# A change to a kernel

A Trainium2 kernel in raw Bass. Each change is traced through the code before it is run; then its result is given, and at the end why.

## The inputs

From the reference program:

~~~python
kernel_name = 'mk_seq_preln_d2_jaxref_r4_53f6dd'
~~~

The reference program's inputs, by name, type and shape:

~~~text
L0_attn_x: float32 [4, 1024, 256]
L0_attn_ln_w: float32 [256]
L0_attn_ln_b: float32 [256]
L0_attn_Wi: float32 [64, 256]
L0_attn_bi: float32 [64]
L0_attn_Wf: float32 [64, 256]
L0_attn_bf: float32 [64]
L0_attn_Wz: float32 [64, 256]
L0_attn_bz: float32 [64]
L0_attn_Wo: float32 [64, 256]
L0_attn_bo: float32 [64]
L0_attn_Wp: float32 [256, 64]
L0_attn_bp: float32 [256]
L0_ffn_w12: float32 [8, 1024, 256]
L0_ffn_w3: float32 [8, 256, 512]
L0_ffn_gate_w: float32 [8, 256]
L1_attn_Q: float32 [64, 256, 16]
L1_attn_K: float32 [64, 256, 16]
L1_attn_V: float32 [64, 256, 16]
L1_attn_W: float32 [256, 64, 16]
L1_ffn_gate_w: bfloat16 [32, 256]
L1_ffn_bias: float32 [32]
L1_ffn_W1: bfloat16 [32, 256, 128]
L1_ffn_W3: bfloat16 [32, 256, 128]
L1_ffn_W2: bfloat16 [32, 128, 256]
L1_ffn_sw1: bfloat16 [128, 256]
L1_ffn_sw3: bfloat16 [128, 256]
L1_ffn_sw2: bfloat16 [256, 128]
~~~

## The kernel

This version passes the check below. Parts that the changes do not touch are left out, as marked.

~~~python
from contextlib import ExitStack
import concourse.bass as bass
from concourse import mybir
F32 = mybir.dt.float32
F32R = mybir.dt.float32r
BF16 = mybir.dt.bfloat16
I32 = mybir.dt.int32
U32 = mybir.dt.uint32
ALU = mybir.AluOpType
ACT = mybir.ActivationFunctionType
AX_X = mybir.AxisListType.X
P = 128
EPS = 1e-5
BIG = -1e30
class Steps:
    def __init__(self, eng, sem):
        self.eng, self.sem, self.base, self.n, self.i, self.per = eng, sem, 0, 0, None, 0
    def loop(self, i, rounds, per):
        assert self.i is None
        self.base += self.n
        self.n, self.i, self.rounds, self.per = 0, i, rounds, per
    def end(self):
        assert self.n == self.per, (self.n, self.per)
        self.base += self.rounds * self.per
        self.n, self.i = 0, None
    def done(self, ins):
        ins.then_inc(self.sem, 1)
        self.n += 1
    def sync(self):
        at = self.base + self.n
        self.eng.wait_ge(self.sem, at if self.i is None else self.i * self.per + at)
def network(nc, x_in, ln_w, ln_b, Wi, bi, Wf, bf, Wz, bz, Wo, bo, Wp, bp, w12, w3, gate0,
            Q, K, V, W, gate1, bias1, W1, W3, W2, sw1, sw3, sw2, out, last_stage=4):
    B, S, D = x_in.shape
    T = B * S
    NT = T // P
    KD = D // P
    N = Wi.shape[0]
    E0, H0 = w12.shape[0], w3.shape[2]
    K0 = 2
    DQ, _, NH = Q.shape
# ... lines 42 to 44 left out
    G = 4
    GT = G * P
    NG = T // GT
    KH = H0 // P
    HT = 2 * H0 // P
    REGION = T + P
    TILES0 = T * K0 // P + E0
    BIGSLOT = 1 << 20
    NPAIR = NH // 2
    QT = S // P
    NC2 = S // 512
    ATT_SCALE = (DQ / D) / DQ
    Z_SCALE = (DQ / D) ** 0.5 * (D / DQ) ** 0.5 / NH
    x_tiles = x_in.rearrange("b (i p) d -> p (b i) d", p=P)
    out_tiles = out.rearrange("b (i p) d -> p (b i) d", p=P)
    routed0 = nc.dram_tensor("routed0", (E0 * REGION, D), F32).ap()
    expert0 = nc.dram_tensor("expert0", (TILES0 * P, D), F32).ap()
    routed1 = nc.dram_tensor("routed1", (E1 * C1, D), F32).ap()
    expert1 = nc.dram_tensor("expert1", (E1 * C1, D), F32).ap()
    with ExitStack() as ctx:
        def sb(name, shape, dt=F32):
            return ctx.enter_context(nc.sbuf_tensor(name, shape, dt))
        def sem(name):
            return ctx.enter_context(nc.semaphore(name))
        X = sb("X", [P, NT, D])
# ... lines 70 to 84 left out
        ctx.enter_context(nc.sbuf_tensor("arena", [P, arena_size], F32))
        at = [arena_at]
        def place(name, shape, dt=F32):
            n = 2 if dt == BF16 else 4
            for s in shape[1:]:
                n *= s
            t = nc.alloc_sbuf_tensor_at(name, shape, dt, offset=at[0])
            at[0] += (n + 31) // 32 * 32
            assert at[0] <= arena_at + 4 * arena_size, (name, at[0] - arena_at - 4 * arena_size)
            return t
        PS = ctx.enter_context(nc.psum_tensor("PS", [P, 8, 512], F32))
# ... lines 96 to 162 left out
        BLOCKS = [(c, j) for c in range(NC2) for j in range(4 * (c + 1))]
        CHUNKS = [(t, c) for t in range(QT) for c in range(t // 4 + 1)]
        PBUF = 4
        at[0] = arena_at
        c_wqk = [place(f"c_wqk{n}", [P, KD, NH, P], F32R) for n in ("_hi", "_lo")]
# ... lines 168 to 170 left out
        c_st = [[place(f"c_st{n}_{h}", [P, KD, P], F32R) for n in ("_hi", "_lo")] for h in range(2)]
# ... lines 172 to 177 left out
        c_q1 = [place(f"c_q1_{h}", [P, S], F32R) for h in range(2)]
        c_k1 = [place(f"c_k1_{h}", [P, S], F32R) for h in range(2)]
        c_q2 = [place(f"c_q2_{h}", [P, S], F32R) for h in range(2)]
        c_k2 = [place(f"c_k2_{h}", [P, S], F32R) for h in range(2)]
        c_v = place("c_v", [P, QT, NH * DQ])
        c_vh = [place(f"c_vh_{h}", [P, QT, DQ]) for h in range(2)]
        c_p = place("c_p", [P, PBUF, 512])
        c_den = [place(f"c_den_{c}", [P, 512]) for c in range(NC2)]
# ... lines 186 to 247 left out
        s_pool = sem("pool_steps")
        s_pass = sem("wait_passed")
        s_aw = sem("a_weights_loaded")
        s_awt = sem("a_weights_transposed")
# ... lines 252 to 305 left out
        s_cwh = sem("c_weights_hi_ready")
        s_cwl = sem("c_weights_lo_ready")
        s_cset = sem("c_constants_made")
        s_cxn = sem("c_xn_ready")
        s_ctp = sem("c_xn_transposed")
        s_cxh = sem("c_xT_hi_ready")
        s_cxl = sem("c_xT_lo_ready")
        s_cw = sem("c_head_weights_staged")
        s_cqk = sem("c_qk_ready")
        s_cqs = sem("c_qk_hi_ready")
        s_cks = sem("c_qk_lo_ready")
        s_ck2 = sem("c_k2_ready")
        s_cv = sem("c_v_ready")
        s_cve = sem("c_v_taken")
        s_cvh = sem("c_head_v_staged")
        s_cS = sem("c_scores_ready")
        s_cmx = sem("c_max_ready")
        s_cmT = sem("c_max_transposed")
        s_cm = sem("c_max_rows_ready")
        s_cT = sem("c_scoresT_ready")
        s_cP = sem("c_probs_ready")
        s_cPu = sem("c_probs_multiplied")
        s_cPa = sem("c_probs_added")
        s_cD = sem("c_den_ready")
        s_cr = sem("c_den_inverted")
# ... lines 331 to 369 left out
        def tile_of(t, n):
            return X[:, bass.ds(t + n, 1), :].rearrange("p a d -> p (a d)")
        RSQRT_STEPS = 11
# ... lines 373 to 385 left out
        LN_STEPS = 2 * G + 1 + RSQRT_STEPS
        def group_statistics(dve, st, t, mul, add):
            for q in range(G):
                st.done(dve.bn_stats(stat[:, q, :], tile_of(t, q)))
            st.sync()
            dve.memset(rtmp[:, :], 0.0)
            for q in range(G):
                st.done(dve.bn_aggr(mv[:, q, :], stat[:, q, :]))
            st.sync()
            st.done(dve.tensor_scalar(var[:, :], mv[:, :, 1], mul, add, ALU.mult, ALU.add))
            st.sync()
            rsqrt(dve, st)
        def normalise_group(dve, st, t, mul, add, xn_ready):
            group_statistics(dve, st, t, mul, add)
            for q in range(G):
                dve.tensor_scalar(xn[:, q, :], tile_of(t, q), mv[:, q, 0:1], rstd[:, q:q + 1],
                                  ALU.subtract, ALU.mult).then_inc(xn_ready, 1)
        def transpose_group(pe, bank):
            for k in range(KD):
                for q in range(G):
                    ins = pe.transpose(PS[:, bank + k, q * P:(q + 1) * P], xn[:, q, k * P:(k + 1) * P], ident[:, :])
            return ins
        def finish_stage(eng, n):
            eng.drain().then_inc(stage_end, 1)
            eng.wait_ge(stage_end, 5 * n)
        def turns(r, heads, pairs, vs, xts):
            chunks = len(CHUNKS) // 2 + (1 if r == 0 else 0)
            return heads * chunks + pairs * (QT // 4) + vs * QT + xts * (S // GT)
        GP = 2 * S // GT
        E0P = E0 // 4
        @block.sync
        def _(sp):
# ... lines 418 to 455 left out
                finish_stage(sp, 2)
            if last_stage >= 3:
                sp.dma_start(c_qkraw[0:DQ, :, :], Q).then_inc(s_cl, 16)
                sp.dma_start(c_qkraw[DQ:2 * DQ, :, :], K).then_inc(s_cl, 16)
                sp.dma_start(c_vraw[:, :, :], V).then_inc(s_cl, 16)
                sp.dma_start(c_wraw[:, :, :, :], W.rearrange("(k p) v h -> p k v h", p=P)).then_inc(s_cl, 16)
                finish_stage(sp, 3)
            if last_stage >= 4:
                sp.dma_start(d_raw[:, 0, :], sw1).then_inc(s_dl, 16)
                sp.dma_start(d_raw[:, 1, :], sw3).then_inc(s_dl, 16)
                sp.dma_start(d_raw2[:, :, :], sw2.rearrange("(k p) i -> p k i", p=P)).then_inc(s_dl, 16)
                sp.dma_start(d_gwraw[:, :], gate1).then_inc(s_dl, 16)
                sp.dma_start(d_bias[:, :], bias1.rearrange("(a e) -> a e", a=1).broadcast_to([P, E1])).then_inc(s_dl, 16)
# ... lines 469 to 482 left out
                sp.wait_ge(s_out, 16 * NG)
            sp.wait_ge({1: s_x1, 2: s_x2}[last_stage], NT) if last_stage < 3 else None
            if last_stage < 4:
                for c in range(NG):
# ... lines 487 to 489 left out
        def _(pool):
# ... lines 491 to 535 left out
            if last_stage >= 3:
# ... lines 537 to 546 left out
                st.sync()
                pool.sem_inc(s_cset, 1)
                pool.wait_ge(s_cl, 16 * 4)
                with pool.Fori(0, NH) as h:
                    pool.wait_ge(s_cstf, h + 1)
                    pool.sem_inc(s_pass, 1)
                    pool.tensor_copy(c_qkst[:, :], c_qkraw[:, :, bass.ds(h, 1)].rearrange("p d a -> p (d a)")).then_inc(s_cst, 1)
                    pool.tensor_copy(c_vst[:, :], c_vraw[:, :, bass.ds(h, 1)].rearrange("p d a -> p (d a)")).then_inc(s_cst, 1)
                with pool.Fori(0, NPAIR) as hp:
                    pool.wait_ge(s_cstf, hp + (NH + 1))
                    pool.sem_inc(s_pass, 1)
                    for h in range(2):
                        pool.tensor_copy(c_wst[:, :, h, :], c_wraw[:, :, :, bass.ds(hp * 2 + h, 1)].rearrange("p k v a -> p k (v a)")).then_inc(s_cst, 1)
                def stage_weights(head, h):
                    for n in range(2):
                        pool.tensor_copy(c_st[h][n][:, :, :], c_wqk[n][:, :, bass.ds(head, 1), :].rearrange("p k a c -> p k (a c)")).then_inc(s_cw, 1)
                def stage_v(head, h):
                    pool.tensor_copy(c_vh[h][:, :, :], c_v[:, :, bass.ds(head * DQ, DQ)]).then_inc(s_cvh, 1)
                def copy_k(H, h):
                    pool.wait_ge(s_cqs, H * 3 + 3)
                    pool.sem_inc(s_pass, 1)
                    pool.tensor_copy(c_k2[h][0:DQ, :], c_k1[h][0:DQ, :].bitcast(F32)).then_inc(s_ck2, 1)
                def head_adds(b, hp, h, nxt):
                    H = b * NH + hp * 2 + h
                    final = isinstance(hp, int) and hp == NPAIR - 1
                    for m, (c, j) in enumerate(BLOCKS):
                        off = max(0, j * P - c * 512)
                        pool.wait_ge(s_cP, H * len(BLOCKS) + (m + 3))
                        if j == 0:
                            pool.wait_ge(s_cD, H * NC2 + (c + 1))
                            pool.sem_inc(s_pass, 1)
                            pool.tensor_copy(c_den[c][:, :], c_p[:, m % PBUF, :]).then_inc(s_cPa, 1)
                        else:
                            pool.wait_ge(s_cPa, H * len(BLOCKS) + (m + PBUF))
                            pool.sem_inc(s_pass, 1)
                            pool.tensor_tensor(c_den[c][:, off:], c_den[c][:, off:], c_p[:, m % PBUF, 0:512 - off], ALU.add).then_inc(s_cPa, 1)
                        if m == 1 and not (final and h == 1):
                            pool.wait_ge(s_cPu, H * len(BLOCKS) + PBUF)
                            pool.sem_inc(s_pass, 1)
                            stage_v(hp * 2 + (h + 1), 1 - h)
                        if m == 2 and (nxt or not final):
                            pool.wait_ge(s_cqk, H + 1)
                            pool.sem_inc(s_pass, 1)
                            stage_weights(h if final else hp * 2 + (h + 2), h)
                        if m == 4 and (nxt or not (final and h == 1)):
                            copy_k(H + 1, 1 - h)
                def batch_adds(b, nxt):
                    def pair_adds(hp):
                        for h in range(2):
                            head_adds(b, hp, h, nxt)
                    pool.wait_ge(s_cve, b + 1)
                    pool.sem_inc(s_pass, 1)
                    stage_v(0, 0)
                    pair_adds(0)
                    with pool.Fori(0, NPAIR // 2 - 1) as i:
                        for n in range(2):
                            pair_adds(i * 2 + (n + 1))
                    pair_adds(NPAIR - 1)
                pool.wait_ge(s_cwl, 2 * NH)
                pool.sem_inc(s_pass, 1)
                for h in range(2):
                    stage_weights(h, h)
                pool.wait_ge(s_cset, 2)
                copy_k(0, 0)
                with pool.Fori(0, B - 1) as b:
                    batch_adds(b, True)
                batch_adds(B - 1, False)
                finish_stage(pool, 3)
            if last_stage >= 4:
                pool.wait_ge(s_dl, 16 * 5)
                pool.tensor_copy(d_rawf[:, :, :], d_raw[:, :, :]).then_inc(s_dcast, 1)
                pool.tensor_copy(d_raw2f[:, :, :], d_raw2[:, :, :]).then_inc(s_dcast, 1)
                pool.tensor_copy(d_gwf[:, :], d_gwraw[:, :]).then_inc(s_dcast, 1)
                pool.wait_ge(s_dz, 16 * (E1 * C1 // P))
                with pool.Fori(0, NG) as g:
                    pool.wait_ge(s_dslot, g + 1)
                    pool.sem_inc(s_pass, 1)
                    for q in range(G):
                        for k in range(K1):
                            pool.indirect_dma_start(
                                routed1, bass.IndirectOffsetOnAxis(ap=d_slot[:, q, k:k + 1], axis=0),
                                xn[:, q, :], None, bounds_check=E1 * C1 - 1, oob_is_err=False).then_inc(s_dscat, 16)
                    pool.wait_ge(s_dscat, g * (16 * G * K1) + 16 * G * K1)
                    pool.sem_inc(s_dxnf, 1)
# ... lines 631 to 649 left out
        def take_experts(act, e0):
            with act.Fori(0, E0P) as f:
                for k in range(KD):
                    act.wait_ge(s_btw, (e0 + f) * 3 + (1 + k))
                    act.activation(b_w12T[:, k, bass.ds((e0 + f) * (2 * H0), 2 * H0)],
                                   PS[:, 2 * k:2 * k + 2, :].rearrange("p a n -> p (a n)"), ACT.Copy).then_inc(s_bwe, 1)
                act.wait_ge(s_btw, (e0 + f) * 3 + 3)
                for k in range(KH):
                    act.activation(b_w3T[:, k, bass.ds((e0 + f) * D, D)], PS[:, 4 + k // 2, (k % 2) * D:(k % 2 + 1) * D],
                                   ACT.Copy).then_inc(s_bwe, 1)
        @block.scalar
        def _(act):
# ... lines 662 to 671 left out
            with act.Fori(0, B // 2) as p:
# ... lines 673 to 679 left out
                for g in range(4):
# ... lines 681 to 684 left out
                    act.activation(dst[:, :], src, fn, bias=a_hbo[:, 0:1] if g == 3 else a_bias[:, g:g + 1],
                                   scale=0.5 if g == 3 else 1.0).then_inc(s_agev, 1)
                act.wait_ge(s_ascan, p * 3 + 1)
                act.activation(a_fs[:, :], a_fs[:, :], ACT.Exp).then_inc(s_aexp, 1)
# ... lines 689 to 724 left out
            if last_stage >= 3:
# ... lines 726 to 732 left out
                with act.Fori(0, NPAIR) as hp:
                    act.wait_ge(s_cwt, hp + (2 * NH + 1))
                    act.activation(c_wo[:, bass.ds(hp, 1), :].rearrange("p a d -> p (a d)"), PS[:, 2, 0:D], ACT.Copy).then_inc(s_cwh, 1)
                act.wait_ge(s_cset, 2)
                def take_xT(batch, g):
                    for k in range(KD):
                        act.wait_ge(s_ctp, batch * (KD * S // GT) + (g * KD + k + 1))
                        act.activation(c_xT[0][:, k, g * GT:(g + 1) * GT], PS[:, 2 + k, :], ACT.Copy).then_inc(s_cxh, 1)
                def take_v(batch, heads, pairs):
                    for t in range(QT):
                        for a in range(2):
                            act.wait_ge(s_cv, batch * (2 * QT) + (t * 2 + a + 1))
                            act.activation(c_v[:, t, a * 512:(a + 1) * 512], PS[:, 2 + a, :], ACT.Copy).then_inc(s_turn[a], 1)
                    for a in range(2):
                        act.wait_ge(s_turn[a], turns(a, heads=heads, pairs=pairs, vs=batch + 1, xts=batch + 1) + 1)
                    act.sem_inc(s_cve, 1)
                def split_hi(H, h, part):
                    qk = PS[:, 0:2, :].rearrange("p a n -> p (a n)")
                    act.wait_ge(s_cqk, H + 1)
                    dst, src = ((c_q1[h][DQ:P, :], qk[0:DQ]), (c_q1[h][0:DQ, :], qk[0:DQ]), (c_k1[h][0:DQ, :], qk[DQ:P]))[part]
                    act.activation(dst, src, ACT.Copy).then_inc(s_cqs, 1)
                def head_exps(b, hp, h, nxt):
                    H = b * NH + hp * 2 + h
                    final = isinstance(hp, int) and hp == NPAIR - 1
                    for m, (c, j) in enumerate(BLOCKS):
                        off = max(0, j * P - c * 512)
                        skip = P if off == 512 - P else 0
                        act.wait_ge(s_cT, H * len(BLOCKS) + (m + 1))
                        act.wait_ge(s_cPu, H * len(BLOCKS) + (m + 1))
                        act.wait_ge(s_cPa, H * len(BLOCKS) + (m + 1))
                        act.activation(c_p[:, m % PBUF, 0:512 - off], PS[:, 4 + m % 2, skip:skip + 512 - off], ACT.Exp,
                                       scale=ATT_SCALE).then_inc(s_cP, 1)
                        if m < 3 and (nxt or not (final and h == 1)):
                            split_hi(H + 1, 1 - h, m)
                        if nxt and final and h == 0 and m in (3, 4):
                            if m == 3:
                                act.wait_ge(s_cqk, b * NH + NH)
                            take_xT(b + 1, m - 3)
                def batch_exps(b, nxt):
                    def pair_exps(hp):
                        for h in range(2):
                            head_exps(b, hp, h, nxt)
                    pair_exps(0)
                    with act.Fori(0, NPAIR // 2 - 1) as i:
                        for n in range(2):
                            pair_exps(i * 2 + (n + 1))
                    pair_exps(NPAIR - 1)
                    if nxt:
                        take_v(b + 1, b * NH + (NH + 1), b * NPAIR + (NPAIR - 1))
                for g in range(S // GT):
                    take_xT(0, g)
                take_v(0, 0, 0)
                for part in range(3):
                    split_hi(0, 0, part)
                with act.Fori(0, B - 1) as b:
                    batch_exps(b, True)
                batch_exps(B - 1, False)
                finish_stage(act, 3)
            if last_stage >= 4:
# ... lines 792 to 819 left out
        def _(dve):
# ... lines 821 to 991 left out
            if last_stage >= 3:
# ... lines 993 to 1000 left out
                with dve.Fori(0, NH) as h:
                    dve.wait_ge(s_cwh, h * 2 + 1)
                    ws = [w[:, :, bass.ds(h, 1), :].rearrange("p k a c -> p k (a c)") for w in c_wqk]
                    dve.tensor_tensor(ws[1], PS[:, 0, 0:KD * P].rearrange("p (k c) -> p k c", k=KD), ws[0].bitcast(F32),
                                      ALU.subtract).then_inc(s_cwl, 1)
                    dve.wait_ge(s_cwh, h * 2 + 2)
                    ws = [w[:, :, bass.ds(h * DQ, DQ)] for w in c_wv]
                    dve.tensor_tensor(ws[1], PS[:, 1, 0:KD * DQ].rearrange("p (k c) -> p k c", k=KD), ws[0].bitcast(F32),
                                      ALU.subtract).then_inc(s_cwl, 1)
                dve.wait_ge(s_cset, 1)
                dve.wait_ge(s_cwh, 2 * NH + NPAIR)
                for m in (c_maskq, c_maskk):
                    st.done(dve.tensor_scalar(m[:, :], m[:, :], BIG, None, ALU.mult))
# ... lines 1014 to 1021 left out
                def make_xn(batch, g):
                    if g:
                        dve.wait_ge(s_ctp, batch * (KD * S // GT) + g * KD)
                    for q in range(G):
                        t = batch * QT + (g * G + q)
                        dve.tensor_scalar(xn[:, q, :], tile_of(t, 0), c_mean[:, bass.ds(t, 1)], c_rstd[:, bass.ds(t, 1)],
                                          ALU.subtract, ALU.mult).then_inc(s_cxn, 1)
                def low_xT(batch, g):
                    for k in range(KD):
                        dve.wait_ge(s_cxh, batch * (KD * S // GT) + (g * KD + k + 1))
                        dve.tensor_tensor(c_xT[1][:, k, g * GT:(g + 1) * GT], PS[:, 2 + k, :],
                                          c_xT[0][:, k, g * GT:(g + 1) * GT].bitcast(F32), ALU.subtract).then_inc(s_turn[k], 1)
                def split_lo(H, h):
                    qk = PS[:, 0:2, :].rearrange("p a n -> p (a n)")
                    dve.wait_ge(s_cqs, H * 3 + 2)
                    dve.tensor_tensor(c_q2[h][0:DQ, :], qk[0:DQ], c_q1[h][0:DQ, :].bitcast(F32), ALU.subtract).then_inc(s_cks, 1)
                    dve.wait_ge(s_cqs, H * 3 + 3)
                    dve.tensor_tensor(c_k1[h][DQ:P, :], qk[DQ:P], c_k1[h][0:DQ, :].bitcast(F32), ALU.subtract).then_inc(s_cks, 1)
                def maximum(H, n):
                    t, c = CHUNKS[n]
                    w = min(512, (t + 1) * P - c * 512)
                    dst = c_max[:, t:t + 1] if t < QT // 2 else c_max2[:, c, t - QT // 2:t - QT // 2 + 1]
                    dve.wait_ge(s_cS, H * len(CHUNKS) + (n + 1))
                    dve.tensor_reduce(dst, PS[:, 2 + n % 2, 0:w], AX_X, ALU.max).then_inc(s_turn[n % 2], 1)
                def max_rows(H, h, used):
                    for r in range(2):
                        dve.wait_ge(s_turn[r], used[r] + 1)
                    dve.tensor_tensor(c_max[:, QT // 2:QT], c_max2[:, 0, :], c_max2[:, 1, :], ALU.max).then_inc(s_cmx, 1)
                    dve.wait_ge(s_cmT, H + 1)
                    dve.tensor_tensor(c_q2[h][DQ:DQ + QT, :].rearrange("p (t q) -> p t q", t=QT),
                                      PS[0:QT, 2:3, 0:P].broadcast_to([QT, QT, P]), c_block[:, :, :], ALU.mult).then_inc(s_turn[0], 1)
                    dve.wait_ge(s_turn[0], used[0] + 2)
                    dve.sem_inc(s_cm, 1)
                def normalise_y(H, h, c, yT):
                    dve.wait_ge(s_cD, H * NC2 + (c + 1 + NC2))
                    dve.wait_ge(s_cyn, H * (2 * NC2) + (2 * c + 2 * NC2))
                    dve.reciprocal(c_rden[:, :], PS[:, 6 + c, 256:512]).then_inc(s_cr, 1)
                    dve.wait_ge(s_cr, H * NC2 + (c + 1))
                    for a in range(2):
                        dst = yT[h * DQ:(h + 1) * DQ, c * 512:(c + 1) * 512].rearrange("p (n a q) -> p n a q", n=2, a=2)[:, :, a, :]
                        dve.tensor_tensor(dst, PS[a * DQ:(a + 1) * DQ, 6 + c, 0:256].rearrange("p (n q) -> p n q", n=2),
                                          c_rden[a * DQ:(a + 1) * DQ, :].rearrange("p (n q) -> p n q", n=2), ALU.mult).then_inc(s_cyn, 1)
                def add_z(b, pair):
                    for n in range(QT // 2):
                        dve.wait_ge(s_cz, pair * (QT // 2) + (n + 1))
                        x = X[:, bass.ds(b * QT + 2 * n, 2), :].rearrange("p a d -> p (a d)")
                        dve.scalar_tensor_tensor(x, PS[:, 2 + n % 2, :], Z_SCALE, x, ALU.mult, ALU.add).then_inc(s_turn[n % 2], 1)
                def head_steps(b, hp, h, nxt, first, par):
                    pair = b * NPAIR + hp
                    H = pair * 2 + h
# ... lines 1072 to 1095 left out
                    if zs:
                        add_z(b, pair - 1)
                def batch_steps(b, nxt):
                    def pair_steps(hp, first, par):
                        for h in range(2):
                            head_steps(b, hp, h, nxt, first, par)
                    pair_steps(0, True, 0)
                    with dve.Fori(0, NPAIR // 2 - 1) as i:
                        for n in range(2):
                            pair_steps(i * 2 + (n + 1), False, 1 - n)
                    pair_steps(NPAIR - 1, False, 1)
                    normalise_y(b * NH + (NH - 1), 1, 1, c_yT[1])
                    add_z(b, b * NPAIR + (NPAIR - 1))
# ... lines 1109 to 1240 left out
        def _(pe):
# ... lines 1242 to 1253 left out
            with pe.Fori(0, B // 2) as p:
# ... lines 1255 to 1273 left out
                for n in range(2 * QT):
# ... lines 1275 to 1279 left out
                    pe.matmul(PS[:, 4 + n % 2, 0:D], ones[b * N:b * N + 1, :], a_bp[b * N:b * N + 1, :],
                              start=False, stop=True).then_inc(s_ay, 1)
                pe.wait_ge(s_x1, p * (2 * QT) + 2 * QT)
            finish_stage(pe, 1)
            if last_stage >= 2:
# ... lines 1285 to 1306 left out
                pe.wait_ge(s_boh, NG + 1)
                pe.matmul(PS[:, 0, 0:E0], onesb[:, :], b_sum[:, :], start=True, stop=True).then_inc(s_bcnt, 1)
                pe.wait_ge(s_bplan, 2)
                pe.sem_inc(s_binf, 2)
# ... lines 1311 to 1340 left out
            if last_stage >= 3:
# ... lines 1342 to 1349 left out
                with pe.Fori(0, NH) as h:
# ... lines 1351 to 1358 left out
                    pe.sem_inc(s_cstf, 1)
                    pe.wait_ge(s_cwl, h * 2 + 2)
                    pe.wait_ge(s_cwh, h * 2 + 2)
                with pe.Fori(0, NPAIR) as hp:
                    pe.wait_ge(s_cst, hp * 2 + (2 * NH + 2))
                    for k in range(KD):
                        ins = pe.transpose(PS[:, 2, k * P:(k + 1) * P], c_wst[:, k, :, :].rearrange("p h v -> p (h v)"), ident[:, :])
                    ins.then_inc(s_cwt, 1)
                    pe.wait_ge(s_cwt, hp + (2 * NH + 1))
                    pe.sem_inc(s_cstf, 1)
                    pe.wait_ge(s_cwh, hp + (2 * NH + 1))
                pe.wait_ge(s_cset, 2)
                pe.sem_inc(s_pass, 1)
                parts = ((0, 0), (1, 0), (0, 1))
                def transpose_x(batch, g, use):
                    pe.wait_ge(s_cxn, batch * QT + (g + 1) * G)
                    for k in range(KD):
                        pe.wait_ge(s_turn[k], use[k] + (g + 1))
                        for q in range(G):
                            ins = pe.transpose(PS[:, 2 + k, q * P:(q + 1) * P], xn[:, q, k * P:(k + 1) * P], ident[:, :])
                        ins.then_inc(s_ctp, 1)
                def values(batch, use):
                    for t in range(QT):
                        for a in range(2):
                            pe.wait_ge(s_turn[a], use[a] + (t + 1))
                            for n, (x, w) in enumerate(parts):
                                for k in range(KD):
                                    ins = pe.matmul(PS[:, 2 + a, :], c_xT[x][:, k, t * P:(t + 1) * P], c_wv[w][:, k, a * 512:(a + 1) * 512],
                                                    start=(n == 0 and k == 0), stop=(n == 2 and k == KD - 1))
                            ins.then_inc(s_cv, 1)
                def project(H, h, c):
                    if c == 0:
                        pe.wait_ge(s_cw, H * 2 + 2)
                        if not (isinstance(H, int) and H == 0):
                            pe.wait_ge(s_cks, H * 2)
                    for n, (w, x) in enumerate(parts):
                        for k in range(KD):
                            ins = pe.matmul(PS[:, c, :], c_st[h][w][:, k, :], c_xT[x][:, k, c * 512:(c + 1) * 512],
                                            start=(n == 0 and k == 0), stop=(n == 2 and k == KD - 1))
                    if c == NC2 - 1:
                        ins.then_inc(s_cqk, 1)
                def scores(H, h, n, use):
                    t, c = CHUNKS[n]
                    w = min(512, (t + 1) * P - c * 512)
                    if n == 0:
                        pe.wait_ge(s_cks, H * 2 + 2)
                    last = (t + 1) * P <= (c + 1) * 512
                    pe.wait_ge(s_turn[n % 2], use[n % 2] + (n // 2 + 1))
                    ins = pe.matmul(PS[:, 2 + n % 2, 0:max(w, 256)], c_q1[h][:, t * P:(t + 1) * P], c_k1[h][:, c * 512:c * 512 + max(w, 256)],
                                    start=True, stop=not last)
                    if last:
                        ins = pe.matmul(PS[:, 2 + n % 2, w - P:w], identb[:, :], c_maskq[:, :], start=False, stop=True)
                    ins.then_inc(s_cS, 1)
                def transpose_max(H, use):
                    pe.wait_ge(s_cmx, H + 1)
                    pe.wait_ge(s_turn[0], use[0] + (len(CHUNKS) // 2 + 1))
                    pe.transpose(PS[0:QT, 2, 0:P], c_max[:, :], ident[:, :]).then_inc(s_cmT, 1)
                def scores_t(H, h, m):
                    c, j = BLOCKS[m]
                    off = max(0, j * P - c * 512)
                    skip = P if off == 512 - P else 0
                    q = slice(c * 512 + off - skip, (c + 1) * 512)
                    n = 512 - off + skip
                    diagonal = j * P >= c * 512
                    if m == 0:
                        pe.wait_ge(s_cm, H + 1)
                        pe.wait_ge(s_ck2, H + 1)
                    pe.wait_ge(s_cP, H * len(BLOCKS) + (m + 1))
                    pe.matmul(PS[:, 4 + m % 2, 0:n], c_k1[h][:, j * P:(j + 1) * P], c_q1[h][:, q], start=True, stop=False)
                    ins = pe.matmul(PS[:, 4 + m % 2, 0:n], c_k2[h][:, j * P:(j + 1) * P], c_q2[h][:, q], start=False, stop=not diagonal)
                    if diagonal:
                        ins = pe.matmul(PS[:, 4 + m % 2, skip:skip + P], identb[:, :], c_maskk[:, :], start=False, stop=True)
                    ins.then_inc(s_cT, 1)
                def outputs(H, h, m):
                    c, j = BLOCKS[m]
                    t0 = max(0, j - 4 * c)
                    p = c_p[:, m % PBUF, :].rearrange("p (n a q) -> p n a q", n=2, a=2)
                    if m == 0:
                        pe.wait_ge(s_cvh, H + 1)
                    pe.wait_ge(s_cP, H * len(BLOCKS) + (m + 3))
                    for a in range(2):
                        tiles = [t for t in (a, a + 2) if t >= t0]
                        if not tiles:
                            continue
                        first, n = (tiles[0] - t0), len(tiles)
                        if n == 2:
                            moving = p[:, :, first % 2, :]
                            dst = PS[a * DQ:(a + 1) * DQ, 6 + c, 0:256].rearrange("p (n q) -> p n q", n=2)
                        else:
                            moving = c_p[:, m % PBUF, first * P:(first + 1) * P]
                            dst = PS[a * DQ:(a + 1) * DQ, 6 + c, P:2 * P]
                        ins = pe.matmul(dst, c_vh[h][:, j, :], moving, start=(j == 0), stop=(t0 == 2 + a))
                    ins.then_inc(s_cPu, 1)
                def denominators(H, c):
                    pe.wait_ge(s_cPa, H * len(BLOCKS) + (PBUF + (4, len(BLOCKS))[c]))
                    d = c_den[c][:, :].rearrange("p (n a q) -> p n a q", n=2, a=2)
                    for a in range(2):
                        ins = pe.matmul(PS[a * DQ:(a + 1) * DQ, 6 + c, 256:512].rearrange("p (n q) -> p n q", n=2),
                                        ones[:, 0:DQ], d[:, :, a, :], start=True, stop=True)
                    ins.then_inc(s_cD, 1)
                def z_of(pair, hp, yT, n, use):
                    pe.wait_ge(s_turn[n % 2], use[n % 2] + (n // 2 + 1))
                    for a in range(2):
                        t = 2 * n + a
                        ins = pe.matmul(PS[:, 2 + n % 2, a * D:(a + 1) * D], yT[:, t * P:(t + 1) * P],
                                        c_wo[:, bass.ds(hp, 1), :].rearrange("p a d -> p (a d)"), start=True, stop=True)
                    ins.then_inc(s_cz, 1)
                def head_products(b, hp, h, nxt, first, par):
                    pair = b * NPAIR + hp
                    H = pair * 2 + h
                    final = isinstance(hp, int) and hp == NPAIR - 1
                    fetch = nxt and final
                    follows = nxt or not (final and h == 1)
                    zs = h == 0 and not first
                    use = [turns(r, heads=H + 1, pairs=pair - 1 if zs else pair, vs=b + 1, xts=b + (2 if fetch else 1)) for r in range(2)]
                    for m in range(len(BLOCKS)):
                        c, j = BLOCKS[m]
                        if j == 0:
                            pe.wait_ge(s_cyn, H * (2 * NC2) + (2 * c + 2))
                        outputs(H, h, m)
                        if m == 1 and (h or not first):
                            denominators(H - 1, 1)
                        if m == 5:
                            denominators(H, 0)
                        if fetch and h == 0 and m in (0, 2):
                            transpose_x(b + 1, m // 2, [u - 2 for u in use])
                        if follows and 3 <= m <= 8:
                            for n in range((m - 3) * 2, (m - 3) * 2 + 2):
                                scores(H + 1, 1 - h, n, use)
                        if nxt or not final:
                            if m in (9, 10):
                                if fetch and h == 0 and m == 9:
                                    for k in range(KD):
                                        pe.wait_ge(s_turn[k], use[k] + 1)
                                project(H + 2, h, m - 9)
                        if follows and m == 9:
                            transpose_max(H + 1, use)
                        if m + 2 < len(BLOCKS):
                            scores_t(H, h, m + 2)
                        elif follows:
                            scores_t(H + 1, 1 - h, m + 2 - len(BLOCKS))
                        if zs and m >= 10:
                            if m == 10:
                                pe.wait_ge(s_cyn, pair * (4 * NC2) + 2 * NC2)
                            used = [use[r] + (7, 6)[r] for r in range(2)]
                            for n in range((m - 10) * 2, (m - 10) * 2 + 2):
                                z_of(pair - 1, hp - 1, c_yT[1 - par], n, used)
                def batch_products(b, nxt):
                    def pair_products(hp, first, par):
                        for h in range(2):
                            head_products(b, hp, h, nxt, first, par)
# ... lines 1510 to 1515 left out
                    heads = b * NH + (NH + 1 if nxt else NH)
                    xts = b + (2 if nxt else 1)
                    denominators(b * NH + (NH - 1), 1)
                    if nxt:
                        values(b + 1, [turns(r, heads=heads, pairs=pair, vs=b + 1, xts=xts) for r in range(2)])
                    pe.wait_ge(s_cyn, pair * (4 * NC2) + 6 * NC2)
                    for n in range(QT // 2):
                        z_of(pair, NPAIR - 1, c_yT[1], n, [turns(r, heads=heads, pairs=pair, vs=b + (2 if nxt else 1), xts=xts) for r in range(2)])
                for g in range(S // GT):
                    transpose_x(0, g, [turns(r, heads=0, pairs=0, vs=0, xts=0) for r in range(2)])
                for k in range(KD):
                    pe.wait_ge(s_turn[k], turns(k, heads=0, pairs=0, vs=0, xts=1) + 1)
                values(0, [turns(r, heads=0, pairs=0, vs=0, xts=1) for r in range(2)])
                for c in range(NC2):
                    project(0, 0, c)
                use0 = [turns(r, heads=0, pairs=0, vs=1, xts=1) for r in range(2)]
                for n in range(len(CHUNKS)):
                    scores(0, 0, n, use0)
                transpose_max(0, use0)
                for c in range(NC2):
                    project(1, 1, c)
                for m in range(2):
                    scores_t(0, 0, m)
                with pe.Fori(0, B - 1) as b:
                    batch_products(b, True)
                batch_products(B - 1, False)
                finish_stage(pe, 3)
            if last_stage >= 4:
# ... lines 1544 to 1552 left out
                with pe.Fori(0, NG) as g:
# ... lines 1554 to 1574 left out
                    for q in range(G):
                        if q >= 2:
                            pe.wait_ge(s_dsa, g * G + (q - 1))
                        pe.matmul(PS[:, 4 + q % 2, 0:D], d_sh[:, q * P:(q + 1) * P], d_s2T[:, :], start=True, stop=True).then_inc(s_dsy, 1)
                    pe.wait_ge(s_dsa, g * G + G)
                pe.sem_inc(s_dinf, 2)
# ... lines 1581 to 1605 left out
_INS = ['L0_attn_x', 'L0_attn_ln_w', 'L0_attn_ln_b', 'L0_attn_Wi', 'L0_attn_bi', 'L0_attn_Wf', 'L0_attn_bf',
# ... lines 1607 to 1609 left out
_OUTS = [((4, 1024, 256), 'float32')]
def kernel(**inputs):
# ... lines 1612 to 1617 left out
    for name in _INS:
        a = _np.ascontiguousarray(inputs[name])
        arrays[f"in_{name}_dram"] = a
        args.append(nc.dram_tensor(f"in_{name}_dram", a.shape, _mybir.dt.from_np(a.dtype), kind="ExternalInput").ap())
    for i, (shape, dtype) in enumerate(_OUTS):
        dt = _mybir.dt.from_np(_np.dtype(dtype))
        args.append(nc.dram_tensor(f"out_{i}_dram", shape, dt, kind="ExternalOutput").ap())
# ... lines 1625 to 1628 left out
~~~

## The check

Each version is built for the chip and then run in the instruction-level simulator with its race detector on. The run must end, and the outputs must be finite and agree with the reference within bounds. A version can fail by a data race, a semaphore race, a deadlock, NaN or inf, wrong values, a read of memory that it has not written, or a refusal by the build. The simulator fills memory that was never written with NaN and refuses most reads of bytes that still belong to an earlier tile.

## Change 1, to the kernel above

~~~diff
--- before.py
+++ after.py
@@ -310,14 +310,13 @@
         s_ctp = sem("c_xn_transposed")
         s_cxh = sem("c_xT_hi_ready")
         s_cxl = sem("c_xT_lo_ready")
-        s_cw = sem("c_head_weights_staged")
+        s_cw = [sem(f"c_head_weights_staged{h}") for h in range(2)]
         s_cqk = sem("c_qk_ready")
         s_cqs = sem("c_qk_hi_ready")
         s_cks = sem("c_qk_lo_ready")
-        s_ck2 = sem("c_k2_ready")
         s_cv = sem("c_v_ready")
         s_cve = sem("c_v_taken")
-        s_cvh = sem("c_head_v_staged")
+        s_cvh = [sem(f"c_head_v_staged{h}") for h in range(2)]
         s_cS = sem("c_scores_ready")
         s_cmx = sem("c_max_ready")
         s_cmT = sem("c_max_transposed")
@@ -459,6 +458,35 @@
                 sp.dma_start(c_qkraw[DQ:2 * DQ, :, :], K).then_inc(s_cl, 16)
                 sp.dma_start(c_vraw[:, :, :], V).then_inc(s_cl, 16)
                 sp.dma_start(c_wraw[:, :, :, :], W.rearrange("(k p) v h -> p k v h", p=P)).then_inc(s_cl, 16)
+                def stage_weights(head, h):
+                    for n in range(2):
+                        sp.dma_start(c_st[h][n][:, :, :].bitcast(F32), c_wqk[n][:, :, bass.ds(head, 1), :].rearrange("p k a c -> p k (a c)").bitcast(F32)).then_inc(s_cw[h], 16)
+                def stage_v(head, h):
+                    sp.dma_start(c_vh[h][:, :, :], c_v[:, :, bass.ds(head * DQ, DQ)]).then_inc(s_cvh[h], 16)
+                def head_operands(b, hp, h, nxt):
+                    H = b * NH + hp * 2 + h
+                    final = isinstance(hp, int) and hp == NPAIR - 1
+                    if not (final and h == 1):
+                        sp.wait_ge(s_cPu, H * len(BLOCKS) + PBUF)
+                        stage_v(hp * 2 + (h + 1), 1 - h)
+                    if nxt or not final:
+                        sp.wait_ge(s_cqk, H + 1)
+                        stage_weights(h if final else hp * 2 + (h + 2), h)
+                def batch_operands(b, nxt):
+                    def pair_operands(hp):
+                        for h in range(2):
+                            head_operands(b, hp, h, nxt)
+                    sp.wait_ge(s_cve, b + 1)
+                    stage_v(0, 0)
+                    with sp.Fori(0, NPAIR - 1) as hp:
+                        pair_operands(hp)
+                    pair_operands(NPAIR - 1)
+                sp.wait_ge(s_cwl, 2 * NH)
+                for h in range(2):
+                    stage_weights(h, h)
+                with sp.Fori(0, B - 1) as b:
+                    batch_operands(b, True)
+                batch_operands(B - 1, False)
                 finish_stage(sp, 3)
             if last_stage >= 4:
                 sp.dma_start(d_raw[:, 0, :], sw1).then_inc(s_dl, 16)
@@ -557,60 +585,35 @@
                     pool.sem_inc(s_pass, 1)
                     for h in range(2):
                         pool.tensor_copy(c_wst[:, :, h, :], c_wraw[:, :, :, bass.ds(hp * 2 + h, 1)].rearrange("p k v a -> p k (v a)")).then_inc(s_cst, 1)
-                def stage_weights(head, h):
-                    for n in range(2):
-                        pool.tensor_copy(c_st[h][n][:, :, :], c_wqk[n][:, :, bass.ds(head, 1), :].rearrange("p k a c -> p k (a c)")).then_inc(s_cw, 1)
-                def stage_v(head, h):
-                    pool.tensor_copy(c_vh[h][:, :, :], c_v[:, :, bass.ds(head * DQ, DQ)]).then_inc(s_cvh, 1)
-                def copy_k(H, h):
-                    pool.wait_ge(s_cqs, H * 3 + 3)
-                    pool.sem_inc(s_pass, 1)
-                    pool.tensor_copy(c_k2[h][0:DQ, :], c_k1[h][0:DQ, :].bitcast(F32)).then_inc(s_ck2, 1)
-                def head_adds(b, hp, h, nxt):
+                def head_adds(b, hp, h):
                     H = b * NH + hp * 2 + h
-                    final = isinstance(hp, int) and hp == NPAIR - 1
                     for m, (c, j) in enumerate(BLOCKS):
                         off = max(0, j * P - c * 512)
                         pool.wait_ge(s_cP, H * len(BLOCKS) + (m + 3))
+                        done, p = H * len(BLOCKS) + (m + PBUF), c_p[:, m % PBUF, 0:512 - off]
                         if j == 0:
                             pool.wait_ge(s_cD, H * NC2 + (c + 1))
                             pool.sem_inc(s_pass, 1)
-                            pool.tensor_copy(c_den[c][:, :], c_p[:, m % PBUF, :]).then_inc(s_cPa, 1)
+                            if c == 0:
+                                pool.tensor_copy(c_den[c][:, :], p).then_inc(s_cPa, 1)
+                        elif j == 1 and c > 0:
+                            pool.sem_inc(s_pass, 1)
+                            pool.tensor_tensor(c_den[c][:, :], c_p[:, (m - 1) % PBUF, :], p, ALU.add).then_inc(s_cPa, 2)
                         else:
-                            pool.wait_ge(s_cPa, H * len(BLOCKS) + (m + PBUF))
+                            pool.wait_ge(s_cPa, done)
                             pool.sem_inc(s_pass, 1)
-                            pool.tensor_tensor(c_den[c][:, off:], c_den[c][:, off:], c_p[:, m % PBUF, 0:512 - off], ALU.add).then_inc(s_cPa, 1)
-                        if m == 1 and not (final and h == 1):
-                            pool.wait_ge(s_cPu, H * len(BLOCKS) + PBUF)
-                            pool.sem_inc(s_pass, 1)
-                            stage_v(hp * 2 + (h + 1), 1 - h)
-                        if m == 2 and (nxt or not final):
-                            pool.wait_ge(s_cqk, H + 1)
-                            pool.sem_inc(s_pass, 1)
-                            stage_weights(h if final else hp * 2 + (h + 2), h)
-                        if m == 4 and (nxt or not (final and h == 1)):
-                            copy_k(H + 1, 1 - h)
-                def batch_adds(b, nxt):
+                            pool.tensor_tensor(c_den[c][:, off:], c_den[c][:, off:], p, ALU.add).then_inc(s_cPa, 1)
+                def batch_adds(b):
                     def pair_adds(hp):
                         for h in range(2):
-                            head_adds(b, hp, h, nxt)
-                    pool.wait_ge(s_cve, b + 1)
-                    pool.sem_inc(s_pass, 1)
-                    stage_v(0, 0)
+                            head_adds(b, hp, h)
                     pair_adds(0)
                     with pool.Fori(0, NPAIR // 2 - 1) as i:
                         for n in range(2):
                             pair_adds(i * 2 + (n + 1))
                     pair_adds(NPAIR - 1)
-                pool.wait_ge(s_cwl, 2 * NH)
-                pool.sem_inc(s_pass, 1)
-                for h in range(2):
-                    stage_weights(h, h)
-                pool.wait_ge(s_cset, 2)
-                copy_k(0, 0)
-                with pool.Fori(0, B - 1) as b:
-                    batch_adds(b, True)
-                batch_adds(B - 1, False)
+                with pool.Fori(0, B) as b:
+                    batch_adds(b)
                 finish_stage(pool, 3)
             if last_stage >= 4:
                 pool.wait_ge(s_dl, 16 * 5)
@@ -749,7 +752,8 @@
                 def split_hi(H, h, part):
                     qk = PS[:, 0:2, :].rearrange("p a n -> p (a n)")
                     act.wait_ge(s_cqk, H + 1)
-                    dst, src = ((c_q1[h][DQ:P, :], qk[0:DQ]), (c_q1[h][0:DQ, :], qk[0:DQ]), (c_k1[h][0:DQ, :], qk[DQ:P]))[part]
+                    dst, src = ((c_q1[h][DQ:P, :], qk[0:DQ]), (c_q1[h][0:DQ, :], qk[0:DQ]),
+                                (c_k1[h][0:DQ, :], qk[DQ:P]), (c_k2[h][0:DQ, :], qk[DQ:P]))[part]
                     act.activation(dst, src, ACT.Copy).then_inc(s_cqs, 1)
                 def head_exps(b, hp, h, nxt):
                     H = b * NH + hp * 2 + h
@@ -762,8 +766,8 @@
                         act.wait_ge(s_cPa, H * len(BLOCKS) + (m + 1))
                         act.activation(c_p[:, m % PBUF, 0:512 - off], PS[:, 4 + m % 2, skip:skip + 512 - off], ACT.Exp,
                                        scale=ATT_SCALE).then_inc(s_cP, 1)
-                        if m < 3 and (nxt or not (final and h == 1)):
-                            split_hi(H + 1, 1 - h, m)
+                        if m in (0, 1, 2, 5) and (nxt or not (final and h == 1)):
+                            split_hi(H + 1, 1 - h, min(m, 3))
                         if nxt and final and h == 0 and m in (3, 4):
                             if m == 3:
                                 act.wait_ge(s_cqk, b * NH + NH)
@@ -782,7 +786,7 @@
                 for g in range(S // GT):
                     take_xT(0, g)
                 take_v(0, 0, 0)
-                for part in range(3):
+                for part in range(4):
                     split_hi(0, 0, part)
                 with act.Fori(0, B - 1) as b:
                     batch_exps(b, True)
@@ -1033,9 +1037,9 @@
                                           c_xT[0][:, k, g * GT:(g + 1) * GT].bitcast(F32), ALU.subtract).then_inc(s_turn[k], 1)
                 def split_lo(H, h):
                     qk = PS[:, 0:2, :].rearrange("p a n -> p (a n)")
-                    dve.wait_ge(s_cqs, H * 3 + 2)
+                    dve.wait_ge(s_cqs, H * 4 + 2)
                     dve.tensor_tensor(c_q2[h][0:DQ, :], qk[0:DQ], c_q1[h][0:DQ, :].bitcast(F32), ALU.subtract).then_inc(s_cks, 1)
-                    dve.wait_ge(s_cqs, H * 3 + 3)
+                    dve.wait_ge(s_cqs, H * 4 + 3)
                     dve.tensor_tensor(c_k1[h][DQ:P, :], qk[DQ:P], c_k1[h][0:DQ, :].bitcast(F32), ALU.subtract).then_inc(s_cks, 1)
                 def maximum(H, n):
                     t, c = CHUNKS[n]
@@ -1386,11 +1390,12 @@
                                     ins = pe.matmul(PS[:, 2 + a, :], c_xT[x][:, k, t * P:(t + 1) * P], c_wv[w][:, k, a * 512:(a + 1) * 512],
                                                     start=(n == 0 and k == 0), stop=(n == 2 and k == KD - 1))
                             ins.then_inc(s_cv, 1)
-                def project(H, h, c):
+                def project(H, nth, h, c):
                     if c == 0:
-                        pe.wait_ge(s_cw, H * 2 + 2)
+                        pe.wait_ge(s_cw[h], nth * 32 + 32)
                         if not (isinstance(H, int) and H == 0):
                             pe.wait_ge(s_cks, H * 2)
+                            pe.wait_ge(s_cqs, H * 4)
                     for n, (w, x) in enumerate(parts):
                         for k in range(KD):
                             ins = pe.matmul(PS[:, c, :], c_st[h][w][:, k, :], c_xT[x][:, k, c * 512:(c + 1) * 512],
@@ -1422,19 +1427,19 @@
                     diagonal = j * P >= c * 512
                     if m == 0:
                         pe.wait_ge(s_cm, H + 1)
-                        pe.wait_ge(s_ck2, H + 1)
+                        pe.wait_ge(s_cqs, H * 4 + 4)
                     pe.wait_ge(s_cP, H * len(BLOCKS) + (m + 1))
                     pe.matmul(PS[:, 4 + m % 2, 0:n], c_k1[h][:, j * P:(j + 1) * P], c_q1[h][:, q], start=True, stop=False)
                     ins = pe.matmul(PS[:, 4 + m % 2, 0:n], c_k2[h][:, j * P:(j + 1) * P], c_q2[h][:, q], start=False, stop=not diagonal)
                     if diagonal:
                         ins = pe.matmul(PS[:, 4 + m % 2, skip:skip + P], identb[:, :], c_maskk[:, :], start=False, stop=True)
                     ins.then_inc(s_cT, 1)
-                def outputs(H, h, m):
+                def outputs(H, nth, h, m):
                     c, j = BLOCKS[m]
                     t0 = max(0, j - 4 * c)
                     p = c_p[:, m % PBUF, :].rearrange("p (n a q) -> p n a q", n=2, a=2)
                     if m == 0:
-                        pe.wait_ge(s_cvh, H + 1)
+                        pe.wait_ge(s_cvh[h], nth * 16 + 16)
                     pe.wait_ge(s_cP, H * len(BLOCKS) + (m + 3))
                     for a in range(2):
                         tiles = [t for t in (a, a + 2) if t >= t0]
@@ -1475,7 +1480,7 @@
                         c, j = BLOCKS[m]
                         if j == 0:
                             pe.wait_ge(s_cyn, H * (2 * NC2) + (2 * c + 2))
-                        outputs(H, h, m)
+                        outputs(H, pair, h, m)
                         if m == 1 and (h or not first):
                             denominators(H - 1, 1)
                         if m == 5:
@@ -1490,7 +1495,7 @@
                                 if fetch and h == 0 and m == 9:
                                     for k in range(KD):
                                         pe.wait_ge(s_turn[k], use[k] + 1)
-                                project(H + 2, h, m - 9)
+                                project(H + 2, pair + 1, h, m - 9)
                         if follows and m == 9:
                             transpose_max(H + 1, use)
                         if m + 2 < len(BLOCKS):
@@ -1527,13 +1532,13 @@
                     pe.wait_ge(s_turn[k], turns(k, heads=0, pairs=0, vs=0, xts=1) + 1)
                 values(0, [turns(r, heads=0, pairs=0, vs=0, xts=1) for r in range(2)])
                 for c in range(NC2):
-                    project(0, 0, c)
+                    project(0, 0, 0, c)
                 use0 = [turns(r, heads=0, pairs=0, vs=1, xts=1) for r in range(2)]
                 for n in range(len(CHUNKS)):
                     scores(0, 0, n, use0)
                 transpose_max(0, use0)
                 for c in range(NC2):
-                    project(1, 1, c)
+                    project(1, 0, 1, c)
                 for m in range(2):
                     scores_t(0, 0, m)
                 with pe.Fori(0, B - 1) as b:
~~~

### Trace

1. Hunks in order.
- `s_cw` and `s_cvh` become per-`h` lists. `s_ck2` is removed.
- SP gains `stage_weights` and `stage_v` as DMAs (+16 each), run in a loop over pairs.
- Pool loses those copies and `copy_k`. Its c=1, j=0 and j=1 adds merge, with `s_cPa` +2.
- ACT `split_hi` gains part 3, which writes `c_k2[h][0:DQ]` from PSUM banks 0-1, partitions 64-127. It is issued at m=5 and in the prologue.
- DVE `split_lo` now waits on multiples of 4.
- PE `project` and `outputs` take `nth`. `project` waits `s_cqs` at `H * 4`, and `scores_t` waits `s_cqs` at `H * 4 + 4`.

2. Constants. DQ = 64 because Q and K each fill half of P. `c_v` is [P, QT, NH*DQ] and is taken in two halves of 512, so NH = 16 and NPAIR = 8. With S = 1024, NC2 = 2, BLOCKS has 4 + 8 = 12 entries and QT = 8. The waits imply starting values: `s_cP` 2, `s_cPa` 4, `s_cPu` 4, `s_cD` 2. The lines that set them are left out, and the diff does not change them.

3. Weight counts. Each staging adds 2*16 = 32 to `s_cw[h]`. Head 0 needs `nth=0`, 32, and head 1 needs 32 on the other semaphore. Head 2 is `project(H + 2, pair + 1, ...)` with pair 0, so 64. SP issues it after `s_cqk` >= 1, and `project(0)` had already waited for the first 32. Only one generation of two DMAs is therefore in flight per semaphore, and the wait asks for both in full. The warning about partial fills from a later DMA, in the Trainium skill's "DMA: Bandwidth & Descriptors", does not apply.

4. Weight indices. The SP loop over hp = 0..6 stages heads hp*2+2 and hp*2+3, so the last is 15. The final pair stages heads 0 and 1 only when `nxt`. For b=0 this makes 8 generations per parity plus the start of the next batch. The final pair of b=0 asks for `pair + 1` = 8, which is value 288 = 9 generations: 1 initial, 7 in the loop, 1 final. This agrees.

5. WAR on `c_st[h]`. SP waits `s_cqk >= H + 1`, which is raised by the last matmul of `project(H)`, and that matmul was the last reader. The sources in `c_wqk` are complete at `s_cwl` = 2*NH, because DVE waited `s_cwh` for the hi part before each subtraction. Closed.

6. V counts. Parity 0 gets `stage_v(0, 0)` plus seven from h=1 heads, 8 per batch. Parity 1 gets eight from h=0 heads. `outputs(H, pair, ...)` needs pair*16+16, so the first pair of b=1 needs 144 = 9 generations on either parity. Writing `c_vh[1-h]` waits `s_cPu` >= 12H+4, which means every output of H-1 is done. At a batch edge `s_cve` rises after `take_v`, which needs `values`, which PE issues after the old outputs. `take_v` cannot overwrite `c_v` under a DMA, because the final head's outputs waited for the last staging before `values` could run.

7. Are the DMA operands legal? Both ends of the weight copy are bitcast to F32, so no casting DMA runs on SP. The cast that only the Pool queue may do is avoided, and bits already rounded to F32R move unchanged. The partition is dim 0 on every pattern, the last dim is contiguous, and neither side is in PSUM. The printed lines show no rule against it.

8. Does moving staging to SP lose Pool's program order? Pool formerly reached `stage_weights` only after its `c_wst` copies from `c_wraw`. SP now needs only `s_cwl` = 32. That matters only if `c_st` shares bytes with `c_wraw` or `c_wst`. Those placements are left out, so this gives no finding.

9. Pool's merged add, H=0. After m=0..3, `s_cPa` is 8. At m=4 Pool waits `s_cP` 7 and `s_cD` 2 and issues no add. At m=5 it waits `s_cP` 8, reads slots 0 and 1, writes `c_den[1]` and adds 2, giving 10. At m=6 the wait is 6+4 = 10, met. At m=11 it is 15, and the sum ends at 16 = 12+4.
ACT reuse of slot 0 at m=8 needs 9 and slot 1 at m=9 needs 10. Both come only from the merged add, after both reads. `denominators(H, 0)` needs 8, and `denominators(H, 1)` needs 16. The missing `s_cPa` wait at m=5 does no harm: the old `c_den[1]` is done with once `s_cD` >= 2H+2.

10. Could the merge deadlock? The m=5 add needs exponentials 4 and 5, in slots 0 and 1. Exponential 5 needs `s_cPa` >= 6, which Pool's m=1 gives. No cycle.

11. `s_cqs`. ACT issues parts at m = 0, 1, 2, 5 with `min(m, 3)`, four per head, and four in the prologue. DVE waits 4H+2 and 4H+3, `scores_t` 4H+4. `project(H)` waits 4H, covering all of ACT's reads by head H-1 from banks 0-1. For `project(H + 2)` at m=9, part 3 of H+1 came after exponential 5 of H, which needs nothing from m=9. No deadlock.

12. `c_k2` bytes. Part 3 of H+1 overwrites what `scores_t(H - 1)` read. Exponential 5 of H waits `s_cT` from matmuls later in PE order, and PE completes matmuls in order. The constants in rows DQ:P are covered by ACT's `s_cset` 2 wait. The value is the same rounded K as part 2, since the source is the same PSUM.

13. Can part 3 and DVE's second subtraction touch banks 0-1 at the same quadrants together? Both read partitions 64-127. In the loop, exponential 5 waits for `scores_t(H, h, 5)`, which PE issues after `scores(H + 1, ..., 0)` waited `s_cks` >= 2(H+1)+2. DVE has finished by then.
In the prologue, `for part in range(4)` issues part 3 right after part 2, while DVE's second subtraction starts on `s_cqs` >= 3. No printed line orders the two reads. The Trainium skill's "PSUM — Partial Sum Buffer" says reads against reads by ScalarE and VectorE in one bank and quadrant collide on silicon. Neither read alters bytes, so values and ordinary dependency tracking are unaffected. This stays open as a hazard that depends on whether the check treats a pair of reads as a bank conflict. The prologue call of `split_lo` is left out (in or before the elided DVE lines).

14. Call sites. All printed uses of `project` and `outputs` carry the new argument, and `s_ck2` has no printed use left. `batch_products` is partly left out.

15. Weighing. Counts, slot reuse and staging order all close. The riskiest new access is ACT's part 3: in the loop it is closed by `pe.wait_ge(s_cks, H * 2 + 2)` ahead of `scores_t`, while in the prologue it is an unordered read beside a read. If anything fails, it is that pair as a bank conflict. As both only read, a pass is the more likely forecast, with B next.

Verdict before the run: it passes the check (chance of passing: 62 in 100).

### Result

The version failed with a data race.

~~~text
PsumBankConflict: PSUM bank conflict (core 0): DVE READ(PS) and the earlier Activation READ(PS) both use PSUM bank 0, partitions 64-95, and nothing orders them: the earlier instruction is Activation instruction #523 and engine DVE is only synchronized with Activation instructions through #522.
Prior Instruction I-2060 : ACT Activation wait:S[c_qk_ready]>=1 out=[dt.float32r@c_k2_0_134_set:[[1024, 64], [1, 1024]]] in=[dt.float32@PS_set+262144:[[4096, 64], [1, 1024]], 0, 1, 0] func=ActivationFunctionType.Copy  update:S[c_qk_hi_ready]++1
Current Instruction I-4644 : DVE TensorTensor wait:S[c_qk_hi_ready]>=3 out=[dt.float32r@c_k1_0_130_set+65536:[[1024, 64], [1, 1024]]] in=[dt.float32@PS_set+262144:[[4096, 64], [1, 1024]], dt.float32@c_k1_0_130_set:[[1024, 64], [1, 1024]]] op=AluOpType.subtract  update:S[c_qk_lo_ready]++1
~~~

## Trying a fix

Step 13 found this fault, in the prologue. Activation #523, waiting on c_qk_ready >= 1, is part 3 into c_k2_0; DVE I-4644, waiting on c_qk_hi_ready >= 3, is the second subtraction. Nothing makes ACT await c_qk_lo_ready >= 2.

~~~diff
--- before.py
+++ after.py
@@ -787,6 +787,8 @@
                     take_xT(0, g)
                 take_v(0, 0, 0)
-                for part in range(4):
+                for part in range(3):
                     split_hi(0, 0, part)
+                act.wait_ge(s_cks, 2)
+                split_hi(0, 0, 3)
                 with act.Fori(0, B - 1) as b:
                     batch_exps(b, True)
~~~

Both subtractions of head 0 need only parts 0 to 2, so the new wait can be met, and part 3 then reads the bank after DVE has finished. Later heads already have this order through scores and s_cT. The wait adds no count. The remaining risk is a fault hidden so far, chiefly SP's weight copies if the left-out placements overlap Pool's staging buffers; that weighs less than the closed orderings. Chance of passing: 83 in 100.

The patched version passed the check.

The pass confirms that the `s_cks` wait closes the reported conflict, and the check found no second fault; the patched version was not run on a chip. It is a cure: part 3 now follows both DVE reads. It gives up only the overlap of part 3 with DVE's subtractions for head 0, and keeps the whole change. A wait on `s_cks` for `H * 2 + 2` inside `split_hi`, for part 3 alone, should serve too.

## Why change 1 failed

The Trainium skill's "PSUM — Partial Sum Buffer" decides it: two engines on one bank and quadrant collide, reads against reads included. Before the change the copy into `c_k2` read SBUF, on Pool (`copy_k`), so part 2 was ACT's last read of these banks for the head. A chip would be harmed too if the reads overlap: that page measured error 1004 and wrong data. This kernel on a chip: not run.

The trace in hindsight. Step 13 found the exact pair, the prologue site and the skill's rule, then left it open as "a hazard that depends on whether the check treats a pair of reads as a bank conflict". It argued that "Neither read alters bytes, so values and ordinary dependency tracking are unaffected". The page says otherwise: colliding reads return wrong data.

Step 15 repeated the error with "As both only read, a pass is the more likely forecast". The prologue call of `split_lo` is left out, but its body is printed: DVE's wait stops at `H * 4 + 3`, and ACT's prologue loop has no wait on DVE between parts 2 and 3.

Step 12 stands: ACT's `s_cT` wait before exponential 5 of H, with PE completing matmuls in order, shows that the matmuls of `scores_t` for H-1 are complete.

Step 13's closure inside the loop stands too, and the patched version relies on it: the patch adds a wait in the prologue only.

To carry over. When a copy's source moves from SBUF to PSUM, look for every access by another engine to the same bank and quadrant that nothing orders against the copy, in the prologue as well as the loop, and count two unordered reads as a conflict. A wait for a partial semaphore count, as here, is one way that such an access arises.
